# A change to a kernel

A Trainium2 kernel in raw Bass. Each change is traced through the code before it is run; then its result is given, and at the end why.

## The inputs

The reference program's inputs, by name, type and shape:

~~~text
x: float32 [2, 1024, 256]
ctx_1024: float32 [2, 154, 256]
mask_BxS2_bf1: bool [2, 154]
mask_Bx1xSxS2_if1: int32 [2, 1, 1024, 154]
L0_attn_W_DKV: float32 [256, 64]
L0_attn_W_UK: float32 [64, 256]
L0_attn_W_UV: float32 [64, 256]
L0_attn_W_UQ: float32 [256, 256]
L0_attn_W_O: float32 [256, 256]
L0_xattn_gm: float32 [256]
L0_xattn_bm: float32 [256]
L0_xattn_gl: float32 [256]
L0_xattn_bl: float32 [256]
L0_xattn_Wq: float32 [256, 1024]
L0_xattn_Wk: float32 [256, 1024]
L0_xattn_Wv: float32 [256, 1024]
L0_xattn_Wo: float32 [1024, 256]
L0_ffn_router_w: float32 [256, 8]
L0_ffn_router_b: float32 [8]
L0_ffn_expert_w: float32 [8, 256, 256]
L0_ffn_expert_b: float32 [8, 256]
L1_attn_Wqkv: float32 [768, 256]
L1_attn_bqkv: float32 [768]
L1_attn_Wproj: float32 [256, 256]
L1_attn_bproj: float32 [256]
L1_xattn_Wq: float32 [256, 256]
L1_xattn_bq: float32 [256]
L1_xattn_Wk: float32 [256, 256]
L1_xattn_bk: float32 [256]
L1_xattn_Wv: float32 [256, 256]
L1_xattn_bv: float32 [256]
L1_xattn_Wo: float32 [256, 256]
L1_xattn_bo: float32 [256]
L1_ffn_w_gate: int32 [768, 256]
L1_ffn_w_up: int32 [768, 256]
L1_ffn_w_down: int32 [256, 768]
L2_attn_in_proj_w: float32 [256, 1024]
L2_attn_conv_w: float32 [512, 4]
L2_attn_conv_b: float32 [512]
L2_attn_x_proj_w: float32 [512, 48]
L2_attn_dt_proj_w: float32 [16, 512]
L2_attn_dt_proj_b: float32 [512]
L2_attn_A_log: float32 [512, 16]
L2_attn_D: float32 [512]
L2_attn_out_proj_w: float32 [512, 256]
L2_attn_ln_g: float32 [256]
L2_attn_ln_b: float32 [256]
L2_attn_ff_w1: float32 [256, 1024]
L2_attn_ff_b1: float32 [1024]
L2_attn_ff_w2: float32 [1024, 256]
L2_attn_ff_b2: float32 [256]
L2_xattn_w_sim: float32 [768]
L2_xattn_b_sim: float32 [1]
L2_xattn_W_qv: float32 [1024, 256]
L2_xattn_b_qv: float32 [256]
L2_ffn_ln1_w: float32 [256]
L2_ffn_ln2_w: float32 [256]
L2_ffn_wq: float32 [256, 256]
L2_ffn_wk: float32 [256, 256]
L2_ffn_wv: float32 [256, 256]
L2_ffn_wo: float32 [256, 256]
L2_ffn_gate_w: float32 [8, 256]
L2_ffn_w1: float32 [8, 512, 256]
L2_ffn_w2: float32 [8, 256, 512]
L2_ffn_w3: float32 [8, 512, 256]
L3_attn_W_DQ: float32 [128, 16]
L3_attn_W_UQ: float32 [16, 128]
L3_attn_W_DKV: float32 [256, 16]
L3_attn_W_UKV: float32 [32, 256]
L3_attn_W_QR: float32 [64, 16]
L3_attn_W_KR: float32 [64, 16]
L3_attn_W_O: float32 [16, 16]
L3_attn_q_norm_w: float32 [16]
L3_attn_k_norm_w: float32 [16]
L3_xattn_Wq: float32 [256, 256]
L3_xattn_Wk: float32 [256, 256]
L3_xattn_Wv: float32 [256, 256]
L3_xattn_Wo: float32 [256, 256]
L3_xattn_bo: float32 [256]
L3_ffn_wq: float32 [256, 256]
L3_ffn_bq: float32 [256]
L3_ffn_wk: float32 [256, 256]
L3_ffn_bk: float32 [256]
L3_ffn_wv: float32 [256, 256]
L3_ffn_bv: float32 [256]
L3_ffn_wo: float32 [256, 256]
L3_ffn_bo: float32 [256]
L3_ffn_ln1_g: float32 [256]
L3_ffn_ln1_b: float32 [256]
L3_ffn_ln2_g: float32 [256]
L3_ffn_ln2_b: float32 [256]
L3_ffn_wr: float32 [256, 8]
L3_ffn_w1: float32 [8, 256, 1024]
L3_ffn_b1: float32 [8, 1024]
L3_ffn_w2: float32 [8, 1024, 256]
L3_ffn_b2: float32 [8, 256]
~~~

## The kernel

This version passes the check below. Parts that the changes do not touch are left out, as marked.

~~~python
from contextlib import ExitStack
import numpy as np
import concourse.bass as bass
from concourse import mybir
F32 = mybir.dt.float32
BF16 = mybir.dt.bfloat16
I32 = mybir.dt.int32
U8 = mybir.dt.uint8
ALU = mybir.AluOpType
ACT = mybir.ActivationFunctionType
AX = mybir.AxisListType
NEG = -1e30
BIG = 1e30
S = 1024
NT = 16
KC = 154
D = 256
QH = 96
QM = 98
class Lane:
    def __init__(self, sem):
        self.sem = sem
        self.items = []
        self.count = 0
        self.seen = {}
    def after(self, toks):
        for sem, value in toks:
            if self.seen.get(sem.name, 0) < value:
                self.seen[sem.name] = value
                self.items.append(waiter(sem, value))
    def put(self, fn, toks=(), inc=True):
        self.after(toks)
        if inc:
            self.count += 1
            self.items.append(counted(fn, self.sem))
        else:
            self.items.append(fn)
        return (self.sem, self.count)
    @property
    def now(self):
        return (self.sem, self.count)
def waiter(sem, value):
    return lambda e: e.wait_ge(sem, value)
def counted(fn, sem):
    return lambda e: fn(e).then_inc(sem, 1)
def bc(ap, shape):
    return ap.broadcast_to(list(shape))
def build(nc, ins, out, phases):
    ctx = ExitStack()
    with ctx:
        def sem(name):
            return ctx.enter_context(nc.semaphore(name))
        pe = Lane(sem("s_pe"))
        ac = Lane(sem("s_act"))
        dv = Lane(sem("s_dve"))
        gp = Lane(sem("s_pool"))
        sp = Lane(sem("s_sp"))
        lanes = [pe, ac, dv, gp]
        TOT = 53200
        AR = ctx.enter_context(nc.sbuf_tensor("AR", [128, TOT], F32))
        PS = ctx.enter_context(nc.psum_tensor("PS", [128, 8, 512], F32))
        def view(off, dims, dt=F32, p0=0, p1=128):
            n = int(np.prod(dims))
            words = n if dt in (F32, I32) else n // 2
            ap = AR[p0:p1, off:off + words]
# ... lines 66 to 72 left out
        class Heap:
            def __init__(self, lo, hi):
                self.lo, self.hi, self.at = lo, hi, lo
            def take(self, dims, dt=F32, p0=0, p1=128):
                n = int(np.prod(dims))
                words = n if dt in (F32, I32) else (n + 1) // 2
                off = self.at
                self.at += words
                assert self.at <= self.hi, (self.at, self.hi)
                return view(off, dims, dt, p0, p1)
            def clear(self):
                self.at = self.lo
        fixed = Heap(0, 10000)
        WA = Heap(10000, 16300)
        WB = [Heap(16300, 18400), Heap(18400, 20500)]
        scr = Heap(20500, TOT)
        X = fixed.take([NT, D])
        XNT = fixed.take([2, 2048])
        consts = fixed.take([840])
        ident = consts[:, 0:128]
        anti = consts[:, 128:256]
        rep16 = consts[0:16, 256:384]
        maskS_f = consts[:, 384:512]
        maskT_f = consts[:, 512:640]
# ... lines 97 to 104 stand in the diff
        maskS = fixed.take([128], BF16)
        maskT = fixed.take([128], BF16)
        def mm(o, l, r, start, stop, w=(), inc=False, tile=None):
            if tile is None:
                return pe.put(lambda e: e.matmul(o, l, r, start=start, stop=stop), w, inc)
            return pe.put(lambda e: e.matmul(o, l, r, start=start, stop=stop, tile_position=tile), w, inc)
        def tr(o, i, idn, w=(), inc=False):
            return pe.put(lambda e: e.transpose(o, i, idn), w, inc)
        def act(o, i, f, w=(), bias=None, scale=None, acc=None):
            kw = {}
            if bias is not None:
                kw["bias"] = bias
            if scale is not None:
                kw["scale"] = scale
            if acc is not None:
                kw["accum_out"] = acc
            return ac.put(lambda e: e.activation(o, i, f, **kw), w)
        def tt(q, o, a, b, op, w=()):
            return q.put(lambda e: e.tensor_tensor(o, a, b, op), w)
        def ts(q, o, a, s1, s2, op0, op1, w=()):
            if op1 is None:
                return q.put(lambda e: e.tensor_scalar(o, a, s1, None, op0), w)
            return q.put(lambda e: e.tensor_scalar(o, a, s1, s2, op0, op1), w)
        def stt(o, a, s, b, op0, op1, w=()):
            return dv.put(lambda e: e.scalar_tensor_tensor(out=o, in0=a, scalar=s, in1=b, op0=op0, op1=op1), w)
        def red(o, a, op, w=(), neg=False):
            if neg:
                return dv.put(lambda e: e.tensor_reduce(o, a, AX.X, op, negate=True), w)
            return dv.put(lambda e: e.tensor_reduce(o, a, AX.X, op), w)
        def cp(q, o, i, w=()):
            if q is ac:
                return act(o, i, ACT.Copy, w)
            return q.put(lambda e: e.tensor_copy(o, i), w)
        def fill(q, o, v, w=()):
            return q.put(lambda e: e.memset(o, v), w)
        def recip(o, i, w=()):
            return dv.put(lambda e: e.reciprocal(o, i), w)
        def dma(o, i, s, w=()):
            sp.after(w)
            sp.items.append(lambda e: e.dma_start(o, i).then_inc(s, 16))
        def barrier():
            toks = [q.now for q in lanes]
            for q in lanes + [sp]:
                q.after(toks)
            for b in range(8):
                pf[b] = []
        pf = {b: [] for b in range(8)}
        turn = [0]
        def evac_lane():
            turn[0] += 1
            return ac if turn[0] % 2 else dv
        class Load:
            def __init__(self, name):
                self.sem = sem(name)
                self.n = 0
            def add(self, o, i, w=()):
                dma(o, i, self.sem, w)
                self.n += 16
            @property
            def ready(self):
                return (self.sem, self.n)
        l0 = Load("d_const")
        l0.add(consts[:, 0:840], ins["consts"])
        lx = Load("d_x")
        for i in range(4):
            lx.add(X[:, 4 * i:4 * i + 4, :],
                   ins["x"].rearrange("b (t p) c -> p (b t) c", p=128)[:, 4 * i:4 * i + 4, :])
        lc = Load("d_ctx")
        lc.add(ctxT, ins["ctxT"].rearrange("p (c n) -> p c n", c=2))
        fill(dv, ones, 1.0)
        cp(dv, identb, ident, [l0.ready])
        cp(dv, maskS, maskS_f)
        cp(dv, maskT, maskT_f)
        dv.after([lx.ready, lc.ready])
        ac.after([lx.ready, lc.ready])
        pe.after([l0.ready, lc.ready])
        gp.after([l0.ready, lc.ready, lx.ready])
        barrier()
        def load_w(heap, name, parts=128, width=None, dt=F32):
            heap_ap = heap.take([ins[name].shape[1]], dt, 0, parts)
            l = Load(f"d_{name}")
            n = ins[name].shape[1]
            half = (n + 1) // 2
            if n > 1024:
                l.add(heap_ap[:, 0:half], ins[name][:, 0:half], [])
                l.add(heap_ap[:, half:n], ins[name][:, half:n], [])
            else:
                l.add(heap_ap, ins[name], [])
            return heap_ap, l.ready
        def stats(src, n, heap, eps, rows=128, w=()):
            st = heap.take([n, 6])
            mv = heap.take([n, 2])
            ve = heap.take([n])
            sd = heap.take([n])
            rs = heap.take([n])
            dv.after(w)
            for i in range(n):
                dv.put(lambda e, i=i: e.bn_stats(st[0:rows, i, :], src(i)))
# ... lines 203 to 205 left out
            t = ts(dv, ve[0:rows], mv[0:rows, :, 1], eps, None, ALU.add, None, [dv.now])
            t = act(sd[0:rows], ve[0:rows], ACT.Sqrt, [t])
            t = recip(rs[0:rows], sd[0:rows], [t])
            dv.after([t])
            return mv, rs
        def normalise(dst, src, mv, rs, i, rows=128, w=()):
            return ts(dv, dst, src, mv[0:rows, i, 0:1], rs[0:rows, i:i + 1], ALU.subtract, ALU.mult, w)
        def to_T(src, dst, chunks, ready, idn=None, mul=None, add=None, banks=range(8), groups=4, order=None):
            idn = ident if idn is None else idn
            toks = []
            nb = len(banks)
            n = 0
            for k in range(groups):
                for c in range(chunks):
                    b = banks[n % nb]
                    n += 1
                    for j in range(4):
                        i = 4 * k + j
                        t = tr(PS[:, b, 128 * j:128 * j + 128], src(i if order is None else order[i], c), idn,
                               pf[b] + ready(i if order is None else order[i]), inc=(j == 3))
                    q = evac_lane()
                    if mul is None:
                        t = cp(q, dst(c, k), PS[:, b, :], [t])
                    else:
                        a = 0.0 if add is None else add(c)
                        t = ts(dv, dst(c, k), PS[:, b, :], mul(c), a, ALU.mult, ALU.add, [t])
                    pf[b] = [t]
                    toks.append(t)
            return toks
        def layer_norm_T(keep=None, mul=None, add=None, idn=None, order=None, src=None, eps=1e-5, twice=False):
            mark = scr.at
            src = X if src is None else src
            mv, rs = stats(lambda i: src[:, i, :], NT, scr, eps)
            xn = keep if keep is not None else scr.take([NT, D])
            done = []
            for i in range(NT):
                done.append(normalise(xn[:, i, :], src[:, i, :], mv, rs, i))
            if twice:
                mv, rs = stats(lambda i: xn[:, i, :], NT, scr, eps, w=[dv.now])
                done = []
                for i in range(NT):
                    done.append(normalise(xn[:, i, :], xn[:, i, :], mv, rs, i))
            toks = to_T(lambda i, c: xn[:, i, 128 * c:128 * c + 128],
                        lambda c, k: XNT[:, c, 512 * k:512 * k + 512], 2, lambda i: [done[i]],
                        idn=idn, mul=mul, add=add, order=order)
            scr.at = mark
            for q in lanes + [sp]:
                q.after(toks + [dv.now])
            return toks
        def rms_T(src, wcol, eps):
            mark = scr.at
            sq = scr.take([2, D])
# ... lines 258 to 260 left out
            xn = scr.take([NT, D])
            last = [(), ()]
            for i in range(NT):
                act(sq[:, i % 2, :], src[:, i, :], ACT.Square, [ac.now], acc=ms[:, i:i + 1])
            t = ts(dv, sd, ms, 1.0 / D, eps, ALU.mult, ALU.add, [ac.now])
            t = act(sd, sd, ACT.Sqrt, [t])
            t = recip(rs, sd, [t])
            done = []
            for i in range(NT):
                done.append(ts(dv, xn[:, i, :], src[:, i, :], rs[:, i:i + 1], None, ALU.mult, None, [t]))
            toks = to_T(lambda i, c: xn[:, i, 128 * c:128 * c + 128],
                        lambda c, k: XNT[:, c, 512 * k:512 * k + 512], 2, lambda i: [done[i]], mul=wcol)
# ... lines 273 to 275 left out
        def add_proj(dst, lhs, nchunks, rhs, bias=None, tiles=range(NT), w=(), banks=range(8)):
            pe.after(w)
            n = 0
            toks = []
            for g in range(0, len(tiles), 2):
                b = banks[n % len(banks)]
                n += 1
                for k in range(2):
                    i = tiles[g + k]
                    o = PS[:, b, 256 * k:256 * k + 256]
                    for c in range(nchunks):
                        last = (c == nchunks - 1) and bias is None
# ... lines 288 to 296 left out
        class Attention:
# ... lines 298 to 357 left out
            def split(self, b, hh, par, t, rows, hq, hk, st):
# ... lines 359 to 396 left out
                t1 = tt(dv, R[0:rows, lo:hi], a[0:rows, lo:hi], first, ALU.subtract, done + self.r_free[x])
# ... lines 398 to 409 left out
            def turn(self, par, t, rows, z, st):
# ... lines 411 to 417 left out
                dst = (self.qS if z == 0 else self.kS)[par]
# ... lines 419 to 495 left out
            def exp_unit(self, s, g, qb, u, side):
# ... lines 497 to 501 left out
                pend = None
# ... lines 503 to 512 left out
                last = None
                for n, (t, jj) in enumerate(steps):
# ... lines 515 to 537 left out
                    pend = (t, jj, rows, lo, pr, e)
                    side()
                last = pv(pend)
# ... lines 541 to 556 left out
            def run(self):
# ... lines 558 to 567 left out
                for u, (s, g, qb) in enumerate(units):
# ... lines 569 to 572 left out
                    if u + 1 < len(units):
# ... lines 574 to 579 left out
                        tot = len(body) + len(own)
# ... lines 581 to 603 left out
        def out_proj(att, wo, bias, dst, wtok):
            barrier()
            toks = to_T(lambda i, c: att.O[:, i, 128 * c:128 * c + 128],
# ... lines 607 to 609 left out
        def plain_qkv(wq, wkv, bias, wtok, kvT=None):
            def f(b, hh, t, rows, hq, hk, ps, w):
# ... lines 612 to 621 left out
                if hq:
                    src, lo, hi = (lambda c: XNT[:, c, r0:r0 + 128]), 0, 128
                else:
                    k0 = KC * b + 128 * t
                    src, lo, hi = (lambda c: ctxT[:, c, k0:k0 + rows]), 128, 384
# ... lines 627 to 643 left out
        def phase_0():
# ... lines 645 to 657 left out
            barrier()
# ... lines 659 to 672 left out
        def phase_1():
# ... lines 674 to 721 left out
            O = scr.take([8, 512])
# ... lines 723 to 730 left out
            barrier()
# ... lines 732 to 738 left out
            def proj(b, j, hds):
# ... lines 740 to 744 left out
                for z, k in ((0, 0), (1, 0), (1, 1), (1, 2), (0, 1)):
                    def piece(z=z, k=k):
                        n = 512 if k < 2 else KC
                        for c in range(2):
                            src = XNT[:, c, b * S + 512 * k:b * S + 512 * k + 512] if k < 2 else fT[:, c, KC * b:KC * b + KC]
# ... lines 750 to 805 left out
            def exp_head(h, y, hd, side):
                hl = h % 8
                steps = [(qb, pr) for qb in range(2) for pr in range(5)]
                pend = []
                late = []
                def pv():
                    qb, pr, px, toks = pend.pop(0)
# ... lines 813 to 910 left out
        def softmax8(l, heap, w=()):
# ... lines 912 to 921 left out
        def first_max(l, heap, w=()):
            mx = heap.take([NT])
            sc = heap.take([NT, 8])
            oh = heap.take([NT, 8])
# ... lines 926 to 945 left out
        def phase_2():
# ... lines 947 to 950 left out
            lb = Load("d_eb")
# ... lines 952 to 959 left out
            oh, t = first_max(p, scr, [t2])
            G = scr.take([NT, 8])
            t = tt(dv, G, oh, p, ALU.mult, [t])
            last = t
            n = 0
            for i in range(NT):
                for e2 in range(4):
# ... lines 967 to 972 left out
                    for k in range(2):
                        t2 = stt(X[:, i, :], PS[:, b, 256 * k:256 * k + 256], G[:, i, 2 * e2 + k:2 * e2 + k + 1], X[:, i, :],
                                 ALU.mult, ALU.add, [t, last])
                        last = t2
# ... lines 977 to 980 left out
        def phase_3():
# ... lines 982 to 992 left out
            O = scr.take([NT, D])
# ... lines 994 to 1028 left out
            barrier()
            to_T(lambda i, c: O[:, i, 128 * c:128 * c + 128], lambda c, k: XNT[:, c, 512 * k:512 * k + 512], 2, lambda i: [])
            barrier()
# ... lines 1032 to 1050 left out
        def phase_5():
# ... lines 1052 to 1063 left out
            hT = [scr.take([6, 512]) for _ in range(2)]
# ... lines 1065 to 1070 left out
        def swiglu_down(item):
            hT, x, nf, wd, gate, dst, k, hr = item
# ... lines 1073 to 1090 left out
        def swiglu(nblk, nf, wg, wu, hT, sg, wd, gate, dst, finish=True):
            for k in range(nblk):
                x = swi["n"] % 2
                swi["n"] += 1
                hr = []
# ... lines 1096 to 1116 left out
        def phase_6():
# ... lines 1118 to 1136 left out
            lb = part(2)
# ... lines 1138 to 1164 left out
            barrier()
            for sq in range(4):
                if sq == 2:
                    barrier()
                    flipped_T()
                    barrier()
# ... lines 1171 to 1194 left out
                for half in range(2):
# ... lines 1196 to 1199 left out
                    src = PS[0:32, 4 + half, :]
                    t1 = cp(dv, bcs[0:32, s_], src, [p, e])
                    t1 = tt(dv, rbc[0:32, 0:512], src, bcs[0:32, s_], ALU.subtract, [t1])
# ... lines 1203 to 1225 left out
                dAf, dBf, hf, cf, Bf = [[], []], [[], []], [[], []], [[], [], []], [[], []]
# ... lines 1227 to 1309 left out
                for i in range(8):
# ... lines 1311 to 1316 left out
                    else:
                        tmp = dA[0][:, i % 2, 0:256]
# ... lines 1319 to 1325 left out
                if sq == 3:
                    barrier()
# ... lines 1328 to 1331 left out
            xn = scr.take([NT, D])
# ... lines 1333 to 1335 left out
            hT = [scr.take([8, 512]) for _ in range(2)]
            hTf = [[], []]
            n = 0
            for k in range(4):
                x = k % 2
                hr = []
# ... lines 1342 to 1352 left out
        def flipped_T():
# ... lines 1354 to 1357 left out
            xn = hp.take([NT, D])
# ... lines 1359 to 1370 left out
        def phase_7():
# ... lines 1372 to 1450 left out
            barrier()
            to_T(lambda i, c: HQ[:, i, 128 * c:128 * c + 128], lambda c, k: hqT[:, c, 512 * k:512 * k + 512], 2, lambda i: [])
            barrier()
            tt(gp, prod[:, 0, :], XNT[:, 0, :], hqT[:, 0, :], ALU.mult)
            tt(dv, prod[:, 1, :], XNT[:, 1, :], hqT[:, 1, :], ALU.mult)
            barrier()
# ... lines 1457 to 1461 left out
        def top2(l, heap, t):
            oh1, t = first_max(l, heap, [t])
            l2 = heap.take([NT, 8])
            t = stt(l2, oh1, NEG, l, ALU.mult, ALU.add, [t])
            oh2, t = first_max(l2, heap, [t])
# ... lines 1467 to 1474 left out
        def phase_8():
            w, wt = W[8]
            WA.clear()
            H = WA.take([NT, D])
# ... lines 1479 to 1485 left out
            barrier()
            rms_T(H, lambda c: l1[:, c:c + 1], 1e-5)
            barrier()
            att = Attention(S, False, plain_qkv(w_seg(w[:, 0:1536]), None, None, wt))
            att.run()
            out_proj(att, wo, None, H, wt)
            barrier()
            scr.clear()
            ring = [scr.take([3072]) for _ in range(2)]
            lds = [Load("d_e8a"), Load("d_e8b")]
            for k in range(2):
                lds[k].add(ring[k], ins["pk8e"][k])
            rms_T(H, lambda c: l2[:, c:c + 1], 1e-5)
            barrier()
            l, t = logits8(lambda c: gw[:, c, :], None, scr)
            oh1, oh2, lm, t = top2(l, scr, t)
            m1 = scr.take([NT])
            m2 = scr.take([NT])
            ta = red(m1, l, ALU.max, [t])
            tb = red(m2, lm, ALU.max, [t])
            t = tt(dv, m2, m2, m1, ALU.subtract, [ta, tb])
            t = act(m2, m2, ACT.Exp, [t])
            t = ts(dv, m1, m2, 1.0, None, ALU.add, None, [t])
            t = recip(m1, m1, [t])
            t = tt(dv, m2, m2, m1, ALU.mult, [t])
            t = tt(dv, oh1, oh1, bc(m1.unsqueeze(2), [128, NT, 8]), ALU.mult, [t])
            t2 = tt(dv, oh2, oh2, bc(m2.unsqueeze(2), [128, NT, 8]), ALU.mult, [t])
            t = tt(dv, oh1, oh1, oh2, ALU.add, [t2])
            dv.after([t])
            G = oh1
            hT = [scr.take([4, 512]) for _ in range(2)]
            sg = [scr.take([512]) for _ in range(2)]
            swiglu_reset()
            for e in range(8):
                x = e % 2
                rg = ring[x]
                w1 = rg[:, 0:1024].rearrange("p (c n) -> p c n", c=2)
                w3 = rg[:, 1024:2048].rearrange("p (c n) -> p c n", c=2)
                w2 = rg[:, 2048:3072].rearrange("p (f n) -> p f n", f=4)
                pe.after([lds[x].ready])
                swiglu(4, 4, lambda f, c, w1=w1: w1[:, c, 128 * f:128 * f + 128], lambda f, c, w3=w3: w3[:, c, 128 * f:128 * f + 128], hT, sg,
                       lambda f, w2=w2: w2[:, f, :], lambda i, e=e: G[:, i, e:e + 1], H, finish=True)
                if e + 2 < 8:
                    lds[x].add(ring[x], ins["pk8e"][e + 2], [pe.now])
            barrier()
            add_H(H)
# ... lines 1532 to 1534 left out
        def phase_9():
# ... lines 1536 to 1544 left out
            layer_norm_T()
# ... lines 1546 to 1555 left out
            t1 = cp(dv, sm[0:16, 0:64], PS[0:16, 0, 0:64], [p])
            t2 = cp(dv, sm[0:16, 64:80], woT)
            p = mm(PS[:, 1, 0:80], rep16, sm[0:16, :], True, True, [t1, t2], inc=True)
            t = tt(dv, BD, bc(PS[:, 1, 0:80].rearrange("p (z d) -> p z d", z=5).unsqueeze(2), [128, 5, 8, 16]),
                   bc(bdm.unsqueeze(1).unsqueeze(3), [128, 5, 8, 16]), ALU.mult, [p])
# ... lines 1561 to 1566 left out
            for i in range(NT):
                x = i % 2
                for hh in range(2):
                    p = mm(PS[:, 2 + x, 256 * hh:256 * hh + 256], XNT[:, hh, 128 * i:128 * i + 128], flat[:, 0:256], True, True, pf[2 + x], inc=(hh == 1))
                a = act(sq[x], PS[:, 2 + x, :].rearrange("p (s n) -> p s n", s=2), ACT.Square, [p] + fr[x])
                pf[2 + x] = [a]
                t = red(RQ[:, i], sq[x].rearrange("p s (h d) -> p s h d", d=16), ALU.add, [a])
                fr[x] = [t]
            rq = RQ.rearrange("p i s h -> p (i s h)")
            t = ts(dv, rq, rq, 1.0 / 16, 1.1920929e-07, ALU.mult, ALU.add, [dv.now])
            t = act(sd, rq, ACT.Sqrt, [t])
            t = recip(rq, sd, [t])
            barrier()
            scr.at = mark
            def qkv(b, hh, t, rows, hq, hk, ps, w):
                r0 = b * S + 128 * t
                return mm(ps[:, 0:512], XNT[:, hh, r0:r0 + 128], flat[:, 0:512], True, True, w, inc=True)
            def post(b, hh, t, ps, w, a):
                t1 = tt(dv, a.rearrange("p z h d -> p (z h) d"), ps[:, 0:256].rearrange("p (h d) -> p h d", d=16),
                        bc(RQ[:, 8 * b + t, hh, :].unsqueeze(2), [128, 16, 16]), ALU.mult, w)
                t2 = tt(dv, a, a, bc(nw.unsqueeze(2), [128, 2, 8, 16]), ALU.mult, [t1])
# ... lines 1588 to 1591 left out
            barrier()
            to_T(lambda i, c: att.O[:, i, 128 * c:128 * c + 128], lambda c, k: XNT[:, c, 512 * k:512 * k + 512], 2, lambda i: [])
            barrier()
            for i in range(0, NT, 2):
                bk = (i // 2) % 8
                for z in range(2):
                    for c in range(2):
                        p = mm(PS[:, bk, 256 * z + 128 * c:256 * z + 128 * c + 128], XNT[:, c, 128 * (i + z):128 * (i + z) + 128], flat[:, 512:640],
# ... lines 1600 to 1606 left out
        def phase_10():
            w, wt = W[10]
            b1 = scr.take([NT, KC])
            bT = scr.take([2, 2048])
            row = scr.take([256], F32, 0, 1)
            ld = Load("d_p10")
            ld.add(row, ins["pk10r"])
            mi = b1.bitcast(I32)
            for b in range(2):
                ld.add(mi[:, 8 * b:8 * b + 8, :], ins["mask32"][b, 0].rearrange("(t p) k -> p t k", p=128))
            layer_norm_T()
            mark = scr.at
            b2 = scr.take([NT, KC])
            an = scr.take([NT])
            for q in lanes:
                q.after([wt, ld.ready])
            t = ts(dv, b1, mi, 0.0, None, ALU.not_equal, None)
            t = red(an, b1, ALU.max, [t])
            t1 = ts(dv, an, an, BIG, None, ALU.mult, None, [t])
            t2 = ts(dv, b2, b1, 2 * BIG, None, ALU.mult, None, [t])
            t2 = tt(dv, b2, b2, bc(an.unsqueeze(2), [128, NT, KC]), ALU.subtract, [t1, t2])
            ts(dv, b1, b1, BIG, -1e9, ALU.mult, ALU.add, [t2])
            for k in range(4):
                for z in range(2):
                    rows = 128 if z == 0 else 26
                    bk = 2 * (k % 4) + z
                    for j in range(4):
                        p = tr(PS[0:rows, bk, 128 * j:128 * j + 128], b2[:, 4 * k + j, 128 * z:128 * z + rows], ident, [t2] + pf[bk], inc=(j == 3))
                    t = cp(evac_lane(), bT[0:rows, z, 512 * k:512 * k + 512], PS[0:rows, bk, :], [p])
                    pf[bk] = [t]
            barrier()
            scr.at = mark
            att = Attention(KC, False, plain_qkv(w_seg(w[:, 0:1536]), None, None, wt), bound=(b1, bT))
            att.run()
            out_proj(att, w_rows(w[:, 1536:2048]), row[0:1, 0:256], X, wt)
        def load_11():
            WB[1].clear()
            W[11] = load_w(WB[1], "pk11")
        def phase_11():
            w, wt = W[11]
            WA.clear()
            H = WA.take([NT, D])
            lw = w[:, 2048:2056].rearrange("p (z c) -> p z c", z=4)
            wr = w[:, 2056:2072].rearrange("p (c n) -> p c n", c=2)
            wo = w_rows(w[:, 1536:2048])
            row = scr.take([1024], F32, 0, 1)
            ld = Load("d_p11")
# ... lines 1654 to 1659 stand in the diff
            barrier()
            att = Attention(S, False, plain_qkv(w_seg(w[:, 0:1536]), None, row[:, 0:768].rearrange("p (s n) -> p s n", s=2), wt))
            att.run()
# ... lines 1663 to 1678 stand in the diff
            oh1, t = first_max(p, scr, [t2])
# ... lines 1680 to 1768 stand in the diff
        loaded = set()
        def load_for(p):
            if p not in loaded:
                loaded.add(p)
                LOADS[p]()
        FN = {0: phase_0, 1: phase_1, 2: phase_2, 3: phase_3, 4: phase_4, 5: phase_5, 6: phase_6, 7: phase_7,
              8: phase_8, 9: phase_9, 10: phase_10, 11: phase_11}
        for p in phases:
            scr.clear()
            load_for(p)
            for nxt, at in AHEAD.items():
                if at == p and nxt in phases:
                    load_for(nxt)
            FN[p]()
            barrier()
        lo = Load("d_out")
        for i in range(4):
            lo.add(out.rearrange("b (t p) c -> p (b t) c", p=128)[:, 4 * i:4 * i + 4, :], X[:, 4 * i:4 * i + 4, :],
                   [q.now for q in lanes])
        sp.after([lo.ready])
        block = ctx.enter_context(nc.Block())
        @block.sync
        def _(e):
            for f in sp.items:
                f(e)
        @block.tensor
        def _(e):
            for f in pe.items:
                f(e)
        @block.scalar
        def _(e):
            for f in ac.items:
                f(e)
        @block.vector
        def _(e):
            for f in dv.items:
                f(e)
        @block.gpsimd
        def _(e):
            for f in gp.items:
                f(e)
def ch(w):
    w = np.asarray(w)
    k, n = w.shape
    return w.reshape(k // 128, 128, n).transpose(1, 0, 2).reshape(128, (k // 128) * n)
def cols(v):
    return np.asarray(v).reshape(-1, 128).T
def pad_rows(w):
    w = np.asarray(w)
    return np.concatenate([w, np.zeros((128 - w.shape[0], w.shape[1]), w.dtype)], 0)
def every(v):
    v = np.asarray(v).reshape(1, -1)
    return np.broadcast_to(v, (128, v.shape[1]))
def seg(wq, wk, wv):
    k = wq.shape[0] // 128
    w = np.stack([np.asarray(a).reshape(k, 128, 2, 128) for a in (wq, wk, wv)], 3)
    return w.transpose(1, 0, 2, 3, 4).reshape(128, -1)
def seg_row(bq, bk, bv):
    return np.stack([np.asarray(a).reshape(2, 128) for a in (bq, bk, bv)], 1).reshape(1, 768)
def cat(*a):
    return np.ascontiguousarray(np.concatenate(a, axis=1))
def constants():
    p = np.arange(128)
    c = np.zeros((128, 840), np.float32)
    c[:, 0:128] = np.eye(128)
    c[:, 128:256] = np.eye(128)[::-1]
    c[0:16, 256:384] = np.tile(np.eye(16), (1, 8))
    c[:, 384:512] = np.where(p[None, :] > p[:, None], NEG, 0.0)
    c[:, 512:640] = np.where(p[:, None] > p[None, :], NEG, 0.0)
# ... lines 1838 to 1845 stand in the diff
    o["consts"] = constants()
    o["x"] = np.asarray(I["x"])
    ctx = np.asarray(I["ctx_1024"])
    o["ctx"] = ctx
    o["ctxT"] = ch(ctx.reshape(308, 256).T)
    o["mask8"] = np.ascontiguousarray(I["mask_BxS2_bf1"]).view(np.uint8).reshape(1, 308)
    o["mask32"] = np.asarray(I["mask_Bx1xSxS2_if1"])
    a = {k[8:]: np.asarray(v) for k, v in I.items() if k.startswith("L0_attn_")}
    ukv = np.stack([a["W_UK"].reshape(64, 2, 128), a["W_UV"].reshape(64, 2, 128)], 2).reshape(64, 512)
    o["pk0"] = cat(ch(a["W_DKV"]), pad_rows(ukv), ch(a["W_UQ"]), ch(a["W_O"]))
    a = {k[9:]: np.asarray(v) for k, v in I.items() if k.startswith("L0_xattn_")}
    o["pk1"] = cat(ch(a["Wq"]), ch(a["Wk"]), ch(a["Wv"]), cols(a["gl"]), cols(a["bl"]), cols(a["gm"]), cols(a["bm"]))
    o["pk1o"] = ch(a["Wo"])
    a = {k[7:]: np.asarray(v) for k, v in I.items() if k.startswith("L0_ffn_")}
    o["pk2"] = cat(ch(a["expert_w"].transpose(1, 0, 2).reshape(256, 2048)), ch(a["router_w"]), every(a["router_b"]))
    o["pk2e"] = a["expert_b"].reshape(1, 2048)
    a = {k[8:]: np.asarray(v) for k, v in I.items() if k.startswith("L1_attn_")}
    o["pk3"] = cat(ch(a["Wqkv"].T), ch(a["Wproj"].T))
    o["pk3r"] = np.concatenate([a["bqkv"], a["bproj"]]).reshape(1, 1024)
    a = {k[9:]: np.asarray(v) for k, v in I.items() if k.startswith("L1_xattn_")}
    o["pk4"] = cat(seg(a["Wq"].T, a["Wk"].T, a["Wv"].T), ch(a["Wo"].T))
    o["pk4r"] = cat(seg_row(a["bq"], a["bk"], a["bv"]), a["bo"].reshape(1, 256))
    a = {k[7:]: np.asarray(v) for k, v in I.items() if k.startswith("L1_ffn_")}
    o["pk5"] = cat(ch(a["w_gate"].T), ch(a["w_up"].T), ch(a["w_down"].T))
    a = {k[8:]: np.asarray(v) for k, v in I.items() if k.startswith("L2_attn_")}
    o["pk6"] = cat(ch(a["in_proj_w"]), ch(np.concatenate([a["x_proj_w"][:, 16:48], a["x_proj_w"][:, 0:16]], 1)), ch(a["out_proj_w"]), ch(a["ff_w1"]), pad_rows(np.concatenate([np.zeros((32, 512), np.float32), a["dt_proj_w"]], 0)), ch(a["conv_w"]),
                   cols(a["conv_b"]), cols(a["dt_proj_b"]), ch(a["A_log"]), cols(a["D"]), cols(a["ln_g"]), cols(a["ln_b"]), cols(a["ff_b1"]),
                   every(a["ff_b2"]))
    o["pk6b"] = ch(a["ff_w2"])
    a = {k[9:]: np.asarray(v) for k, v in I.items() if k.startswith("L2_xattn_")}
    o["pk7"] = cat(ch(a["W_qv"]), cols(a["w_sim"]))
    o["pk7r"] = np.concatenate([a["b_qv"], a["b_sim"]]).reshape(1, 257)
    a = {k[7:]: np.asarray(v) for k, v in I.items() if k.startswith("L2_ffn_")}
    o["pk8"] = cat(seg(a["wq"].T, a["wk"].T, a["wv"].T), ch(a["wo"].T), cols(a["ln1_w"]), cols(a["ln2_w"]), ch(a["gate_w"].T))
    o["pk8e"] = np.stack([cat(ch(a["w1"][e].T), ch(a["w3"][e].T), ch(a["w2"][e].T)) for e in range(8)])
    a = {k[8:]: np.asarray(v) for k, v in I.items() if k.startswith("L3_attn_")}
    o["pk9"] = cat(a["W_DQ"], np.ascontiguousarray(a["W_UQ"].T), ch(a["W_DKV"]), ch(a["W_UKV"].T), pad_rows(a["W_KR"]), pad_rows(a["W_QR"]),
                   pad_rows(a["W_O"].T), every(a["q_norm_w"]), every(a["k_norm_w"]))
    a = {k[9:]: np.asarray(v) for k, v in I.items() if k.startswith("L3_xattn_")}
    o["pk10"] = cat(seg(a["Wq"].T, a["Wk"].T, a["Wv"].T), ch(a["Wo"].T))
    o["pk10r"] = a["bo"].reshape(1, 256)
    a = {k[7:]: np.asarray(v) for k, v in I.items() if k.startswith("L3_ffn_")}
# ... lines 1888 to 1895 stand in the diff
    from concourse import mybir as _mybir
    from concourse.bass_utils import run_bass_kernel_spmd as _run
    nc = _bacc.Bacc("TRN2", target_bir_lowering=False, num_devices=1)
    arrays = layout(inputs)
    ins = {}
    for name, a in arrays.items():
        ins[name] = nc.dram_tensor(f"in_{name}", a.shape, _mybir.dt.from_np(a.dtype), kind="ExternalInput").ap()
    out = nc.dram_tensor("out_0", (2, 1024, 256), _mybir.dt.float32, kind="ExternalOutput").ap()
    build(nc, ins, out, range(12))
    r = _run(nc, [{f"in_{k}": v for k, v in arrays.items()}], core_ids=[0])
    return r.results[0]["out_0"]
~~~

## The check

Each version is built for the chip and then run in the instruction-level simulator with its race detector on. The run must end, and the outputs must be finite and agree with the reference within bounds. A version can fail by a data race, a semaphore race, a deadlock, NaN or inf, wrong values, a read of memory that it has not written, or a refusal by the build. The simulator fills memory that was never written with NaN and refuses most reads of bytes that still belong to an earlier tile.

## Change 1, to the kernel above

~~~diff
--- before.py
+++ after.py
@@ -97,8 +97,7 @@
         upper = consts[:, 640:768]
         bdm = consts[:, 768:776]
         rev = consts[:, 776:784]
-        kb64 = consts[:, 784:785]
-        kb65 = consts[:, 785:786]
+        el8 = consts[:, 786:794]
         ctxT = fixed.take([2, 308])
         ones = fixed.take([128])
         identb = fixed.take([128], BF16)
@@ -1654,6 +1653,10 @@
             ld.add(row, ins["pk11r"])
             for q in lanes:
                 q.after([wt, ld.ready])
+            zt = WA.take([1024])
+            sp.after([fill(gp, zt, 0.0)])
+            zero_rows(xg, 4096, zt)
+            zero_done = zeros.ready
             layer_norm_T(keep=H)
             barrier()
             layer_norm_T(src=H, mul=lambda c: lw[:, 0, c:c + 1], add=lambda c: lw[:, 1, c:c + 1])
@@ -1663,16 +1666,12 @@
             out_proj(att, wo, row[0:1, 768:1024], H, wt)
             barrier()
             scr.clear()
-            ring = [scr.take([4104]) for _ in range(2)]
-            b2 = scr.take([2048], F32, 0, 1)
+            ring = [scr.take([4360]) for _ in range(2)]
             lds = [Load("d_e11a"), Load("d_e11b")]
-            lb = Load("d_b2")
-            lb.add(b2, ins["pk11b"])
             for k in range(2):
                 lds[k].add(ring[k], ins["pk11e"][k])
-            layer_norm_T(src=H, mul=lambda c: lw[:, 2, c:c + 1], add=lambda c: lw[:, 3, c:c + 1])
-            barrier()
-            pe.after([lb.ready])
+            xn = scr.take([NT, D])
+            layer_norm_T(src=H, keep=xn, mul=lambda c: lw[:, 2, c:c + 1], add=lambda c: lw[:, 3, c:c + 1])
             l, t = logits8(lambda c: wr[:, c, :], None, scr)
             p, r, t2 = softmax8(l, scr, [t])
             t2 = tt(dv, p, p, bc(r.unsqueeze(2), [128, NT, 8]), ALU.mult, [t2])
@@ -1680,89 +1679,170 @@
             l2 = scr.take([NT, 8])
             t = stt(l2, oh1, NEG, l, ALU.mult, ALU.add, [t])
             oh2, t = first_max(l2, scr, [t])
-            loc = [scr.take([8, NT]) for _ in range(2)]
-            tot = [scr.take([8, NT + 1]) for _ in range(2)]
-            of = [scr.take([8, NT + 1]) for _ in range(2)]
+            ohs = (oh1, oh2)
+            loc, tot, t = places(ohs, scr, t)
+            drop = scr.take([8, NT])
+            idf = scr.take([2, NT])
+            idx = scr.take([2, NT], I32)
+            tmp = scr.take([NT, 8])
+            e512 = bc(el8.unsqueeze(2), [128, 8, NT])
+            for z in range(2):
+                t = ts(dv, drop, loc[z], 512.0, None, ALU.is_ge, None, [t])
+                t = stt(loc[z], e512, 512.0, loc[z], ALU.mult, ALU.add, [t])
+                t = stt(loc[z], drop, 131072.0, loc[z], ALU.mult, ALU.add, [t])
+                t = tt(dv, tmp, ohs[z], loc[z].rearrange("p e i -> p i e"), ALU.mult, [t])
+                t = red(idf[:, z, :], tmp, ALU.add, [t])
+                t = cp(dv, idx[:, z, :], idf[:, z, :], [t])
+                lsc = scatter_rows(xg, 4095, xn, idx[:, z, :], [t, zero_done])
+                t = ts(dv, drop, drop, -1.0, 1.0, ALU.mult, ALU.add, [t])
+                t = tt(dv, ohs[z], ohs[z], drop.rearrange("p e i -> p i e"), ALU.mult, [t])
+            G = scr.take([NT, 8])
+            g2 = scr.take([2, NT])
+            dn = scr.take([NT])
+            t = tt(dv, G, oh1, oh2, ALU.add, [t])
+            t = tt(dv, G, G, p, ALU.mult, [t])
+            t = red(dn, G, ALU.add, [t])
+            t = ts(dv, dn, dn, 1.1920929e-07, None, ALU.max, None, [t])
+            t = recip(dn, dn, [t])
+            t = ts(dv, dn, dn, 0.8, None, ALU.mult, None, [t])
+            t = tt(dv, G, G, bc(dn.unsqueeze(2), [128, NT, 8]), ALU.mult, [t])
+            for z in range(2):
+                t = tt(dv, tmp, ohs[z], G, ALU.mult, [t])
+                t = red(g2[:, z, :], tmp, ALU.add, [t])
+            dv.after([t])
+            XE = [scr.take([4, D]) for _ in range(2)]
+            Y = [scr.take([4, D]) for _ in range(2)]
+            hT = [scr.take([8, 512]) for _ in range(2)]
+            ye = scr.take([NT, D])
+            yz = [xn, ye]
+            lxe = [Load("d_xe0"), Load("d_xe1")]
+            lye = [Load("d_ye0"), Load("d_ye1")]
+            xef, hf = [[], []], [[], []]
+            xt_free = [[] for _ in range(4)]
+            def load_x(e):
+                lxe[e % 2].add(XE[e % 2], xg[512 * e:512 * e + 512, :].rearrange("(j p) c -> p j c", p=128), [lsc.ready] + xef[e % 2])
+            def turn_x(e):
+                toks = []
+                for c in range(2):
+                    bk = 6 + c
+                    for j in range(4):
+                        t = tr(PS[:, bk, 128 * j:128 * j + 128], XE[e % 2][:, j, 128 * c:128 * c + 128], ident,
+                               [lxe[e % 2].ready] + pf[bk], inc=(j == 3))
+                    v = XNT[:, c, 512 * (e % 4):512 * (e % 4) + 512]
+                    t = ts(dv, v, PS[:, bk, :], lw[:, 2, c:c + 1], lw[:, 3, c:c + 1], ALU.mult, ALU.add, [t] + xt_free[e % 4])
+                    pf[bk] = [t]
+                    toks.append(t)
+                xef[e % 2] = [pe.now]
+                return toks
+            def down(item):
+                e, w2, b2, hr = item
+                x = e % 2
+                for i2 in range(2):
+                    bk = 4 + i2
+                    for z in range(2):
+                        i = 2 * i2 + z
+                        for f in range(8):
+                            t = mm(PS[:, bk, 256 * z:256 * z + 256], hT[x][:, f, 128 * i:128 * i + 128], w2[:, f, :], f == 0, f == 7, pf[bk] + hr,
+                                   inc=(f == 7))
+                    t2 = tt(dv, Y[x][:, 2 * i2:2 * i2 + 2, :], PS[:, bk, :].rearrange("p (k c) -> p k c", k=2),
+                            bc(b2.unsqueeze(1), [128, 2, D]), ALU.add, [t, lye[x].ready])
+                    pf[bk] = [t2]
+                hf[x] = [t]
+                lye[x].add(yg[512 * e:512 * e + 512, :].rearrange("(j p) c -> p j c", p=128), Y[x], [t2])
+            load_x(0)
+            load_x(1)
+            for z in range(2):
+                fill(gp, yz[z], 0.0, [lsc.ready, gp.now])
+            xt = turn_x(0)
+            pend = None
+            for e in range(8):
+                y = e % 2
+                w1 = ring[y][:, 0:2048].rearrange("p (c n) -> p c n", c=2)
+                w2 = ring[y][:, 2048:4096].rearrange("p (f n) -> p f n", f=8)
+                bb = ring[y][:, 4096:4104]
+                b2 = ring[y][:, 4104:4360]
+                for q in (pe, ac, dv):
+                    q.after([lds[y].ready])
+                hr = []
+                pe.after(xt)
+                for f in range(8):
+                    bk = f % 4
+                    for c in range(2):
+                        t = mm(PS[:, bk, :], w1[:, c, 128 * f:128 * f + 128], XNT[:, c, 512 * (e % 4):512 * (e % 4) + 512], c == 0, c == 1, pf[bk], inc=(c == 1))
+                    if f % 2:
+                        t = act(hT[y][:, f, :], PS[:, bk, :], ACT.Relu, [t] + hf[y], bias=bb[:, f:f + 1])
+                    else:
+                        t = ts(dv, hT[y][:, f, :], PS[:, bk, :], bb[:, f:f + 1], 0.0, ALU.add, ALU.max, [t] + hf[y])
+                    pf[bk] = [t]
+                    hr.append(t)
+                xt_free[e % 4] = [pe.now]
+                if e + 1 < 8:
+                    xt = turn_x(e + 1)
+                if e + 2 < 8:
+                    load_x(e + 2)
+                if pend is not None:
+                    down(pend)
+                    if e + 1 < 8:
+                        z = (e + 1) % 2
+                        lds[z].add(ring[z], ins["pk11e"][e + 1], [pe.now, ac.now, dv.now])
+                pend = (e, w2, b2, hr)
+            down(pend)
+            combine(yg, 4095, yz, idx, g2, [lye[0].ready, lye[1].ready], H)
+        def places(ohs, heap, t):
+            loc = [heap.take([8, NT]) for _ in range(2)]
+            tot = [heap.take([8, NT + 1]) for _ in range(2)]
+            of = [heap.take([8, NT + 1]) for _ in range(2)]
+            on = heap.take([NT + 1])
             fill(dv, tot[0], 0.0)
             fill(dv, tot[1], 0.0)
-            zz = fill(dv, of[0], 0.0)
-            zz = fill(dv, of[1], 0.0)
-            on = scr.take([NT + 1])
             zz = fill(dv, on, 1.0)
-            for z, oh in ((0, oh1), (1, oh2)):
+            for z, oh in enumerate(ohs):
                 f = oh.rearrange("p i e -> p (i e)")
-                p1 = mm(PS[:, 2 * z + 1, 0:128], upper, f, True, True, [t], inc=True)
-                p2 = mm(PS[:, 2 * z + 2, 0:128], ones, f, True, True, (), inc=True)
+                p1 = mm(PS[:, 2 * z + 1, 0:128], upper, f, True, True, [t] + pf[2 * z + 1], inc=True)
+                p2 = mm(PS[:, 2 * z + 2, 0:128], ones, f, True, True, pf[2 * z + 2], inc=True)
                 t1 = cp(dv, tot[z][:, :, 1:NT + 1], PS[:, 2 * z + 2, 0:128].rearrange("p (i e) -> p e i", e=8), [p2, zz])
+                pf[2 * z + 2] = [t1]
                 if z == 1:
                     t1 = cp(dv, tot[1][:, :, 0], of[0][:, :, NT], [t1, dv.now])
                 for e in range(8):
                     t2 = dv.put(lambda q, e=e, z=z: q.tensor_tensor_scan(out=of[z][:, e, :], data0=on, data1=tot[z][:, e, :],
                                                                         initial=0.0, op0=ALU.mult, op1=ALU.add), [t1])
                 t2 = tt(dv, loc[z], PS[:, 2 * z + 1, 0:128].rearrange("p (i e) -> p e i", e=8), of[z][:, :, 0:NT], ALU.add, [p1, t2])
-                t2 = ts(dv, loc[z], loc[z], -1.0, 512.0, ALU.add, ALU.is_lt, [t2])
-                t2 = tt(dv, oh, oh, loc[z].rearrange("p e i -> p i e"), ALU.mult, [t2])
-            G = scr.take([NT, 8])
-            dn = scr.take([NT])
-            t = tt(dv, G, oh1, oh2, ALU.add, [t2])
-            t = tt(dv, G, G, p, ALU.mult, [t])
-            t = red(dn, G, ALU.add, [t])
-            t = ts(dv, dn, dn, 1.1920929e-07, None, ALU.max, None, [t])
-            t = recip(dn, dn, [t])
-            t = ts(dv, dn, dn, 0.8, None, ALU.mult, None, [t])
-            t = tt(dv, G, G, bc(dn.unsqueeze(2), [128, NT, 8]), ALU.mult, [t])
-            barrier()
-            hT = [scr.take([8, 512]) for _ in range(2)]
-            hf = [[], []]
-            last = {}
-            st = {"pend": None, "n": 0, "o": 0}
-            def down(item):
-                x, w2, e, k, hr = item
-                for i2 in range(2):
-                    bk = 4 + st["o"] % 4
-                    st["o"] += 1
-                    for z in range(2):
-                        i = 2 * i2 + z
-                        for f in range(8):
-                            mm(PS[:, bk, 256 * z:256 * z + 256], hT[x][:, f, 128 * i:128 * i + 128], w2[:, f, :], f == 0, False, pf[bk] + hr)
-                        t = mm(PS[:, bk, 256 * z:256 * z + 256], ones[0:1, 0:128], b2[0:1, 256 * e:256 * e + 256], False, True, (), inc=True)
-                    for z in range(2):
-                        i = 4 * k + 2 * i2 + z
-                        t2 = stt(H[:, i, :], PS[:, bk, 256 * z:256 * z + 256], G[:, i, e:e + 1], H[:, i, :], ALU.mult, ALU.add,
-                                 [t] + last.get(i, []))
-                        last[i] = [t2]
-                    pf[bk] = [t2]
-                hf[x] = [t]
-            for e in range(8):
-                y = e % 2
-                w1 = ring[y][:, 0:2048].rearrange("p (c n) -> p c n", c=2)
-                w2 = ring[y][:, 2048:4096].rearrange("p (f n) -> p f n", f=8)
-                bb = ring[y][:, 4096:4104]
-                for q in (pe, ac, dv):
-                    q.after([lds[y].ready])
+                pf[2 * z + 1] = [t2]
+                t2 = ts(dv, loc[z], loc[z], -1.0, None, ALU.add, None, [t2])
+            return loc, of[1][:, :, NT], t2
+        def move_rows(o, oo, i, io, bound, s):
+            return lambda e: e.indirect_dma_start(o, oo, i, io, bounds_check=bound, oob_is_err=False).then_inc(s, 16)
+        rows_moved = {}
+        def rows_load(name):
+            if name not in rows_moved:
+                rows_moved[name] = Load(name)
+            return rows_moved[name]
+        def scatter_rows(dst, bound, src, idx, w):
+            l = rows_load("d_scatter")
+            gp.after(w)
+            for i in range(NT):
+                gp.items.append(move_rows(dst, bass.IndirectOffsetOnAxis(idx[:, i:i + 1], 0), src[:, i, :], None, bound, l.sem))
+                l.n += 16
+            return l
+        def combine(src, bound, yz, idx, g2, w, H):
+            gp.after(w)
+            for z in range(2):
                 for k in range(4):
-                    x = st["n"] % 2
-                    st["n"] += 1
-                    hr = []
-                    for f in range(8):
-                        bk = f % 4
-                        for c in range(2):
-                            t = mm(PS[:, bk, :], w1[:, c, 128 * f:128 * f + 128], XNT[:, c, 512 * k:512 * k + 512], c == 0, c == 1, pf[bk], inc=(c == 1))
-                        if f % 2:
-                            t = act(hT[x][:, f, :], PS[:, bk, :], ACT.Relu, [t] + hf[x], bias=bb[:, f:f + 1])
-                        else:
-                            t = ts(dv, hT[x][:, f, :], PS[:, bk, :], bb[:, f:f + 1], 0.0, ALU.add, ALU.max, [t] + hf[x])
-                        pf[bk] = [t]
-                        hr.append(t)
-                    if st["pend"] is not None:
-                        down(st["pend"])
-                    st["pend"] = (x, w2, e, k, hr)
-                down(st["pend"])
-                st["pend"] = None
-                if e + 2 < 8:
-                    lds[y].add(ring[y], ins["pk11e"][e + 2], [pe.now, ac.now, dv.now])
+                    l = Load(f"d_gather{bound}_{z}_{k}")
+                    for i in range(4 * k, 4 * k + 4):
+                        gp.items.append(move_rows(yz[z][:, i, :], None, src, bass.IndirectOffsetOnAxis(idx[:, z, i:i + 1], 0), bound, l.sem))
+                        l.n += 16
+                    for i in range(4 * k, 4 * k + 4):
+                        stt(H[:, i, :], yz[z][:, i, :], g2[:, z, i:i + 1], H[:, i, :], ALU.mult, ALU.add, [l.ready, dv.now])
             barrier()
             add_H(H)
+        zeros = Load("d_zero")
+        def zero_rows(dst, rows, z):
+            for k in range(rows // 512):
+                zeros.add(dst[512 * k:512 * k + 512, :].rearrange("(p j) c -> p (j c)", p=128), z)
+        xg = nc.dram_tensor("xg", (4096, D), F32, kind="Internal").ap()
+        yg = nc.dram_tensor("yg", (4096, D), F32, kind="Internal").ap()
         LOADS = {0: load_0, 1: load_1, 2: load_2, 3: load_3, 4: load_4, 5: load_5, 6: load_6, 7: load_7, 8: load_8, 9: load_9,
                  10: load_10, 11: load_11}
         AHEAD = {1: 0, 3: 2, 4: 3, 5: 4, 6: 5, 7: 6, 8: 7, 9: 8, 10: 9, 11: 10}
@@ -1838,8 +1918,7 @@
     c[:, 640:768] = p[:, None] <= p[None, :]
     c[:, 768:776] = (p[:, None] // 16) == np.arange(8)[None, :]
     c[:, 776:784] = 8.0 - np.arange(8)[None, :]
-    c[64, 784] = 1.0
-    c[65, 785] = 1.0
+    c[:, 786:794] = np.arange(8)[None, :]
     return c
 def layout(I):
     o = {}
@@ -1888,8 +1967,7 @@
     o["pk11"] = cat(seg(a["wq"], a["wk"], a["wv"]), ch(a["wo"]), cols(a["ln1_g"]), cols(a["ln1_b"]), cols(a["ln2_g"]), cols(a["ln2_b"]),
                     ch(a["wr"]))
     o["pk11r"] = cat(seg_row(a["bq"], a["bk"], a["bv"]), a["bo"].reshape(1, 256))
-    o["pk11b"] = a["b2"].reshape(1, 2048)
-    o["pk11e"] = np.stack([cat(ch(a["w1"][e]), ch(a["w2"][e]), cols(a["b1"][e])) for e in range(8)])
+    o["pk11e"] = np.stack([cat(ch(a["w1"][e]), ch(a["w2"][e]), cols(a["b1"][e]), every(a["b2"][e])) for e in range(8)])
     return {k: np.ascontiguousarray(v) for k, v in o.items()}
 def kernel(**inputs):
     import concourse.bacc as _bacc
~~~

### Trace

1. The diff in order.
 - Constants: `kb64`/`kb65` go; `el8 = consts[:, 786:794]` comes, holding 0..7.
 - Phase 11 start: `zt` (1024 words of WA) is filled on gp, then eight DMAs zero `xg`.
 - Expert setup: `ring` grows to 4360 words; `b2` and `d_b2` go; `xn` is kept from `layer_norm_T`, and a barrier goes.
 - Routing: `places` gives slots; `drop`, `idf`, `idx` follow, then 32 indirect scatters from `xn` to `xg` on `d_scatter`.
 - Experts: `XE`, `Y`, `hT`, `ye`; semaphores `d_xe*`, `d_ye*`; banks 0-3 up, 4-5 down, 6-7 transposes.
 - `combine`: 32 gathers from `yg` into `yz = [xn, ye]`, eight `d_gather` semaphores, `stt` into H.
 - Host: `pk11b` goes; `pk11e` gains `every(b2)`.

2. Constants and layout. Columns 786 to 793 lie inside 840, and the initial DMA loads `consts[:, 0:840]`. Each `pk11e` row is 2048 + 2048 + 8 + 256 = 4360, equal to `ring`. `bb` is 4096:4104 and `b2` is 4104:4360. Other uses of `kb64` would stand in omitted lines.

3. Zeroing. WA spans 6300 words; H takes 4096 and `zt` 1024, total 5120. `sp.after([fill(gp, zt, 0.0)])` orders the reads of `zt`. Eight DMAs of 512 rows cover 4096 rows; `zeros.ready` is 128, so `zero_done` is the full total and no partial value is waited for. The first `scatter_rows` waits for it on gp. Never-scattered rows of `xg` are therefore zero, not NaN.

4. Was the removed barrier needed? `layer_norm_T` ends with `q.after(toks + [dv.now])` for each lane and sp, so the evacuations and the reads of `xn` by PE are complete before `logits8`. Released statistics space is safe on the same waits. The lost `pe.after([lb.ready])` belonged to the deleted `b2` row.

5. `places`. For z = 0 banks 1 and 2 are used, for z = 1 banks 3 and 4, each with `pf`. The former fills of `of` go, but the scan writes all 17 columns of each of 8 rows. `tot` column 0 is zero for z = 0, and the copy from `of[0][:, :, NT]` waits for `dv.now`. The scan waits for `t1`, which itself waited for `zz`, the fill of `on`.

6. Index values. Expert 3, position 511: 3·512 + 511 = 2047. Expert 7, 511: 4095, equal to the bound. Position 512 sets `drop`, adding 131072, beyond 4095, so the row is skipped. Unselected experts vanish under `ohs[z]`. z = 1 positions start after z = 0 totals, so two kept rows never share a slot. `drop` is then inverted and masks `ohs[z]` before G is formed, so a dropped row has `g2` = 0. The old normalisation is unchanged. Values match.

7. Scatter waits. gp waits for `[t, zero_done]`, with `t` the copy to `idx[:, z, :]`. After both trips the same `Load` holds 512, and `load_x` evaluates `lsc.ready` then. Only a total is waited for, so 32 DMAs sharing the semaphore cannot satisfy it early. Actual destination rows are disjoint; how the detector treats run-time addresses is not stated.

8. Expert pipeline.
 - e = 0: `turn_x(1)`, `load_x(2)` with `xef[0]` from `turn_x(0)`.
 - e = 1: `down(0)`, then expert 2 is loaded into ring 0 after `pe.now`, `ac.now`, `dv.now`, which include the last readers of `w2` and `b2`.
 - e = 6: `down(5)`, expert 7 into ring 1. e = 7: `down(6)`, no load; then `down(7)`.
 `lds[0].ready` at e = 2 is 32, and that DMA was queued at e = 1. On sp, `load_x(e + 2)` precedes the store of `Y` for e − 1, and it needs only the earlier transposes, so no cycle appears.

9. Reuse and PSUM. `XNT` slot 0 is rewritten at e = 4 after `xt_free[0]`. `Y[x]` is written after `lye[x].ready`, 16 for e = 2, so each semaphore has one store in flight. Bank 4's two groups run one after the other, and the evacuation waits for the second. Banks 0-3 guard f = 4 with `pf[0]`. First use of banks 6-7 follows `lxe`, hence the scatter and all routing reads. No bank conflict emerges.

10. Space. Ring 8720, `xn` 4096, `XE` 2048, `Y` 2048, `hT` 8192, `ye` 4096: 29200 of 32700 words. New routing tiles add 817 + 320 + 176 = 1313, leaving 2187 for `logits8`, softmax and two `first_max` calls. Their full takes are omitted; the printed ones are 272 words per `first_max`. The total cannot be formed, but nothing printed exceeds it.

11. The fills before the gathers. Quoted: `fill(gp, yz[z], 0.0, [lsc.ready, gp.now])`. For z = 0, `gp.now` is the `zt` fill; for z = 1 it is the `xn` fill. With gp count n after `xn`, the `ye` fill raises it to n + 1. Who waits for n + 1 before the gathers into `ye`? `combine` runs `gp.after(w)` with only `[lye[0].ready, lye[1].ready]`. Those stores depend on sp, dv, pe and ac; the chains through `lds`, `lxe` and `lye` contain no pool value past the scatter. `gp.seen` for `s_pool` therefore stops at n. `barrier()` comes only after the gathers.

12. Does the queue itself order it? The memset of `ye` writes through the Pool cores; the gather's bytes arrive by SDMA. The GPSIMD page of the Trainium skill says completion gates what waits on an instruction's semaphore, and that a core may start the next Pool instruction while others still write the previous output. One pair of Q7 cores generates descriptors, so the other cores' zero writes to `ye` have no stated order with the gather. In time the gap is eight experts long, but the required wait is absent. The first fill, to `xn`, is closed by the second fill's wait.

13. The remaining gathers. `lye` totals are 64 each, so all of `yg` is written. Each `d_gather` counts four DMAs to 64, and `stt` waits for 64 and `dv.now`. Skipped rows keep zeros, if the fill has landed.

14. Weighing. Values, slots, semaphore totals and ring reuse hold. The one printed gap is the `ye` memset against the z = 1 gathers, a write-write pair on the same SBUF bytes with no semaphore between. A detector that credits Pool program order would let it through; otherwise a data race is the expected first failure.

Verdict before the run: it fails with a data race (chance of passing: 45 in 100).

### Result

The version failed with a data race.

~~~text
RaceCondition: Single-core race (core 0)
WRITE(AR) without proper synchronization with prior op WRITE(AR) which is Pool instruction #675, but this WRITE is only synchronized with Pool instructions through #674. The current op is SDMA packets on SWDGE queue 0 (qPoolDynamic) engines 0,1,2,3,4,5,6,7,8,9,10,11,12,13,14,15 (#48 on engine 0).
Prior Instruction I-52370 :  PL Memset wait:S[s_pool]>=635 out=[dt.float32@AR_set+47893:[[53200, 128], [1, 4096]]] mode=Const constant=0  update:S[s_pool]++1
Current Instruction I-52423 :  PL DMACopy out=[dt.float32@AR_set+47893:[[53200, 128], [1, 256]]] in=[dt.float32@yg_set:[[256, 4096], [1, 256]], dt.int32@AR_set+35285:[[53200, 128], [1, 1]], R[Pool_val_4095_52421]] queue=qPoolDynamic mode=Copy oob_is_err=False cce_op=AluOpType.bypass single_packet=False ant_dge_precooked=False  update:S[d_gather4095_1_0]+=16
~~~

## Trying a fix

Step 11 found it: Pool instruction #675 is the `ye` memset, the second `fill(gp, yz[z], 0.0, ...)`, and SDMA write #48 is the first z = 1 gather on `d_gather4095_1_0`. Pool's waits reach only #674, the `xn` fill. `combine` must also wait for the last fill's `s_pool` count.

~~~diff
--- before.py
+++ after.py
@@ -1788,5 +1788,5 @@
                 pend = (e, w2, b2, hr)
             down(pend)
-            combine(yg, 4095, yz, idx, g2, [lye[0].ready, lye[1].ready], H)
+            combine(yg, 4095, yz, idx, g2, [lye[0].ready, lye[1].ready, gp.now], H)
         def places(ohs, heap, t):
             loc = [heap.take([8, NT]) for _ in range(2)]
~~~

The last counted Pool instruction before `combine` is the `ye` fill. With `gp.now` in the list, `gp.after` emits one wait ahead of all 32 gathers. The fill needs nothing later, so no deadlock arises and no space is taken. The remaining risk is a second fault behind this one, in the `yg` gathers, their `idx` reads, or the values. Chance of passing: 85 in 100.

The patched version passed the check.

The pass confirms that the one added wait closes the race on `ye`; it was not run on a chip. The patch cures the fault. It gives up only the freedom of the z = 0 gathers to start before the `ye` fill ends.

## Why change 1 failed

To the detector, a DMA issued by Pool is not ordered behind an earlier Pool memset by its queue position. The message shows this, and the GPSIMD page of the Trainium skill agrees that completion gates only what waits on the instruction's semaphore.

Before the change, `down` added the expert results from PSUM straight into H. There was no buffer zeroed on Pool and then filled by gathers, so nothing needed this wait.

On a chip, eight experts of work between the fill and the gathers make it improbable in time that zeros overwrite gathered rows; not run.

The trace in hindsight. Steps 11 and 12 decided it, and they hold: the missing wait for n + 1 and the lack of order from the Pool queue. The message settles the doubt in step 14 about a detector "that credits Pool program order": it does not.

Step 10's sums recount to 29200 and 1313, leaving 2187, but its list of what must fit there leaves out the 128 words of `l2`; the build accepted the space. The patched version's pass settles, for the simulator, step 7's question about scatter addresses. Steps 2 and 10 rested partly on left-out lines, and so did step 11 in "For z = 0, `gp.now` is the `zt` fill", since the attention between the two may also use Pool; the verdict does not depend on it.

To carry over. When a Pool instruction such as a memset writes a buffer that a Pool-issued DMA later writes or reads, check that Pool, before it issues the DMA, has an explicit drain or a wait for that instruction's own count or for something ordered after it. The wait may stand with the DMA or earlier on the queue, but a wait for the instruction before the memset is not enough.
